# A change to a kernel

A Trainium2 kernel in raw Bass. Each change is traced through the code before it is run; then its result is given, and at the end why.

## The inputs

From the reference program:

~~~python
kernel_name = 'mk_dlrm_tower_d1_rec_r8_2ba5e7'
~~~

The reference program's inputs, by name, type and shape:

~~~text
dense_ctx: float32 [512, 16]
ids: int32 [512, 39]
tbl_0: float32 [1000, 16]
tbl_1: float32 [125000, 16]
tbl_2: float32 [1000, 16]
tbl_3: float32 [125000, 16]
tbl_4: float32 [12500, 16]
tbl_5: float32 [1000, 16]
tbl_6: float32 [125000, 16]
tbl_7: float32 [12500, 16]
tbl_8: float32 [1250, 16]
tbl_9: float32 [12500, 16]
tbl_10: float32 [125000, 16]
tbl_11: float32 [125000, 16]
tbl_12: float32 [12500, 16]
tbl_13: float32 [125000, 16]
tbl_14: float32 [1000, 16]
tbl_15: float32 [12500, 16]
tbl_16: float32 [1250, 16]
tbl_17: float32 [12500, 16]
tbl_18: float32 [1250, 16]
tbl_19: float32 [125000, 16]
tbl_20: float32 [1250, 16]
tbl_21: float32 [125000, 16]
tbl_22: float32 [125000, 16]
tbl_23: float32 [12500, 16]
tbl_24: float32 [125000, 16]
tbl_25: float32 [1250, 16]
tbl_26: float32 [1000, 16]
tbl_27: float32 [12500, 16]
tbl_28: float32 [125000, 16]
tbl_29: float32 [1250, 16]
tbl_30: float32 [125000, 16]
tbl_31: float32 [12500, 16]
tbl_32: float32 [1250, 16]
tbl_33: float32 [1250, 16]
tbl_34: float32 [1250, 16]
tbl_35: float32 [1000, 16]
tbl_36: float32 [1000, 16]
tbl_37: float32 [1000, 16]
tbl_38: float32 [125000, 16]
W_top1: float32 [272, 512]
b_top1: float32 [512]
W_top2: float32 [512, 256]
b_top2: float32 [256]
W_top3: float32 [256, 1]
L0_rec_W0: float32 [1, 1521, 128]
L0_rec_W1: float32 [1, 4992, 128]
~~~

## The kernel

This version passes the check below. Parts that the changes do not touch are left out, as marked.

~~~python
from contextlib import ExitStack
import numpy as np
import concourse.bass as bass
from concourse import mybir
ALU = mybir.AluOpType
ACT = mybir.ActivationFunctionType
F32 = mybir.dt.float32
F32R = mybir.dt.float32r
BF16 = mybir.dt.bfloat16
I32 = mybir.dt.int32
P = 128
FIELDS = 39
DIM = 16
BATCH = 512
HALF = 20
UNIT = 64
UNITS = BATCH // UNIT
BLOCK = 32
BLOCKS = BATCH // BLOCK
GROUP = 128
GROUPS = BATCH // GROUP
COLS = BLOCK * DIM
SUB = P // DIM
SUBS = BLOCK // SUB
WIDE = FIELDS + 1
TILES = 6
LEFT = FIELDS * (FIELDS + 1) // 2 - TILES * P
QUAD = 32
H1, H2 = 512, 256
def first_of_pair():
    return [p % FIELDS for p in range(P)]
def pair_tiles():
    first = first_of_pair()
# ... lines 34 to 38 left out
        open_fields.sort(key=lambda i: (need[i], i))
# ... lines 40 to 50 left out
    for _ in range(TILES):
        tiles.append([partners[i].pop() for i in first])
    return tiles
def part_row(field, part):
    return 64 * (field // HALF) + part * HALF + field % HALF
def selections():
# ... lines 57 to 59 left out
    for n, fields in enumerate(tiles):
# ... lines 61 to 68 left out
        for part in range(3):
# ... lines 70 to 72 left out
    first, none = first_of_pair(), FIELDS * FIELDS
    ij = np.full((TILES + 1, P), none)
    ji = np.full((TILES + 1, P), none)
    for t, second in enumerate(pair_tiles()):
        for p, (i, j) in enumerate(zip(first, second)):
            ij[t, p] = i * FIELDS + j
            if i != j:
                ji[t, p] = j * FIELDS + i
    for quadrant in range(4):
        for i in range(LEFT):
            ij[TILES, QUAD * quadrant + i] = i * FIELDS + i
    return ij, ji
def build(nc, table, ids, w0_ij, w0_ji, w1, sel, back, ident, dense, wt1, bt1, wt2, bt2, wt3, out):
    ctx = ExitStack()
    with ctx:
        def sb(name, shape, dt=F32):
            return ctx.enter_context(nc.sbuf_tensor(name, shape, dt))
        def bank(name, shape=(P, COLS), dt=F32):
            return ctx.enter_context(nc.psum_tensor(name, list(shape), dt))
        def sem(name):
            return ctx.enter_context(nc.semaphore(name))
        NPROD, NPART = 4, 6
        WARM_AFTER, WARM = 12, 26
        ids_sb = sb("ids_sb", [P, UNITS + 1, HALF], I32)
        rows = sb("rows", [P, UNITS, HALF], I32)
        gathered = sb("gathered", [P, 2, HALF, DIM])
        rest = sb("rest", [P, HALF, DIM])
        parts = sb("parts", [P, 2, DIM, 64], BF16)
        turned = sb("turned", [P, 2, UNIT * DIM], BF16)
        sel_f = sb("sel_f", [P, TILES + 2, P])
        sel_sb = sb("sel_sb", [P, TILES + 2, P], BF16)
# ... lines 104 to 111 left out
        first = sb("first", [P, 2, COLS])
# ... lines 113 to 117 left out
        x1 = sb("x1", [P, COLS])
        turned_hi = sb("turned_hi", [P, 2, SUBS, P], F32R)
        turned_lo = sb("turned_lo", [P, 2, SUBS, P], F32R)
        columns = sb("columns", [P, 2, UNIT // SUB, 2, WIDE], F32R)
        diag = sb("diag", [P, 2, SUBS, 2, SUB * WIDE], F32R)
        dots = sb("dots", [P, 2, WIDE, GROUP])
        w1_sb = sb("w1_sb", [P, FIELDS, P])
        dense_sb = sb("dense_sb", [P, GROUPS, DIM])
        dense_t = sb("dense_t", [DIM, BATCH])
        wt1_sb = sb("wt1_sb", [P, 2, H1])
        wtd_sb = sb("wtd_sb", [DIM, H1])
# ... lines 129 to 132 left out
        z2 = sb("z2", [P, GROUP])
# ... lines 134 to 138 left out
        sums = [bank(f"sums{i}") for i in range(2)]
        ring = [bank(f"ring{i}") for i in range(2)]
        tower = bank("tower")
# ... lines 142 to 144 left out
        w1_in = sem("w1_in")
        ring_low = sem("ring_low")
        tower_in = sem("tower_in")
        ready = sem("ready")
        zeroed = sem("zeroed")
        rows_ready = sem("rows_ready")
        nearly_in = sem("nearly_in")
# ... lines 152 to 154 left out
        ring_full = sem("ring_full")
        ring_drained = sem("ring_drained")
# ... lines 157 to 165 left out
        square_used = sem("square_used")
        sums_stored = sem("sums_stored")
        diag_in = [sem(f"diag_in{i}") for i in range(2)]
        tower_full = sem("tower_full")
        tower_drained = sem("tower_drained")
        stored = sem("stored")
        LATE = 1
        steps = [0, 1, 2, 3, "S", 4, 5]
        copy_order = [("first", 0), ("second", 0, 0), ("second", 0, 1), ("second", 0, 2)]
        copies_before = {}
        for k in range(BLOCKS):
            late = k == LATE
            for step, new in ((0, [("second", k, 3)]),
                              (1, [("squares", k), ("second", k, 4)]),
                              (2, [("first", k + 1)] * (not late) + [("second", k, 5)]),
                              (3, [("second", k + 1, 0)] * (not late)),
                              (4, [("first", k + 1), ("second", k + 1, 0)] if late else [("second", k + 1, 1)]),
                              (5, [("second", k + 1, 1)] * late + [("second", k + 1, 2)])):
                copies_before[k, step] = [x for x in new if x[1] < BLOCKS]
                copy_order += copies_before[k, step]
        copy_no = {what: n for n, what in enumerate(copy_order)}
        ring_order = [("dense", 0), ("field", 0, 0), ("field", 0, 1), ("columns", 0)]
        ring_after = {}
        for k in range(BLOCKS + 1):
            late = k == LATE
            fields, columns_of = [("field", k // 2 + 1, 0), ("field", k // 2 + 1, 1)], [("columns", k // 2 + 1)]
            for step, new in ((0, fields * (not late)),
                              (1, [("x1", k - 1)]),
                              (3, [("dot", k - 1, 0)]),
                              ("S", [("dot", k - 1, 1)] + fields * late),
                              (4, [("dot", k - 1, 2)] + columns_of * (not late)),
                              (5, [("dot", k - 1, 3)] + columns_of * late)):
                ring_after[k, step] = [x for x in new if (k > 0 if x[0] in ("x1", "dot") else k % 2 and k < BLOCKS - 1)]
                ring_order += ring_after[k, step]
        ring_no = {what: n for n, what in enumerate(ring_order)}
        low_no = {what: n for n, what in enumerate(x for x in ring_order if x[0] in ("columns", "x1"))}
        NMLP = 4
        tower_fills, tower_stores, spread = {}, {}, {}
        for g in range(GROUPS - 1):
            k = 4 * (g + 1)
            spread[g] = 3 if g == GROUPS - 2 else 2
            fills, stores = (((2, 4), (3, 1), (3, 4), (4, 1)), ((3, 0), (3, 2), (3, 5), (4, 2)))
            if g < GROUPS - 2:
                fills, stores = (((3, 4), (4, 0), (4, 3), (4, 5)), ((3, 5), (4, 2), (4, 4), (4, 5)))
            for n, (dk, step) in enumerate(fills):
                tower_fills[k + dk, step] = (g, n)
            for n, (dk, step) in enumerate(stores):
                tower_stores[k + dk, step] = (g, n)
        def by_sub(of):
            return of[:, 0:UNIT // SUB * WIDE].rearrange("p (s i) -> p s i", i=WIDE)
        block = ctx.enter_context(nc.Block())
        @block.sync
        def _(sp):
            sp.dma_start(ids_sb[:], ids).then_inc(ids_in, 16)
            sp.dma_start(sel_f[:], sel).then_inc(sel_in, 16)
            sp.dma_start(back_f[:], back).then_inc(sel_in, 16)
            sp.dma_start(ident_f[:], ident).then_inc(sel_in, 16)
            sp.dma_start(w0a[:], w0_ij).then_inc(w0_in, 16)
            sp.dma_start(w0b[:], w0_ji).then_inc(w0_in, 16)
            sp.dma_start(dense_sb[:], dense.rearrange("(g b) d -> b g d", b=GROUP)).then_inc(tower_in, 16)
            sp.dma_start(wt1_sb[:], wt1[0:2 * P, :].rearrange("(k p) n -> p k n", p=P)).then_inc(tower_in, 16)
            sp.dma_start(wtd_sb[:], wt1[2 * P:2 * P + DIM, :]).then_inc(tower_in, 16)
            sp.dma_start(wt2_sb[:], wt2.rearrange("(k p) n -> p k n", p=P)).then_inc(tower_in, 16)
            sp.dma_start(wt3_sb[:], wt3).then_inc(tower_in, 16)
            sp.dma_start(bt1_sb[:], bt1).then_inc(tower_in, 16)
            sp.dma_start(bt2_sb[:], bt2).then_inc(tower_in, 16)
            sp.dma_start(w1_sb[:], w1.rearrange("(i j) h -> j i h", i=FIELDS)).then_inc(w1_in, 16)
            sp.wait_ge(zeroed, 4)
            for k in range(BLOCKS):
                u, s0 = k // 2, SUBS * (k % 2)
                sp.wait_ge(ring_low, low_no["columns", u] + 1)
                if k >= 2:
                    sp.wait_ge(ring_full, ring_no["dot", k - 2, SUBS - 1] + 1)
                for b in range(SUB):
                    sp.dma_start(diag[DIM * b:DIM * b + DIM, k % 2, :, :, WIDE * b:WIDE * b + WIDE].bitcast(F32),
                                 columns[DIM * b:DIM * b + DIM, u % 2, s0:s0 + SUBS, :, :].bitcast(F32))\
                        .then_inc(diag_in[k % 2], 16)
            sp.wait_ge(tower_drained, NMLP * GROUPS)
            sp.dma_start(out.rearrange("b o -> o b"), y[:]).then_inc(stored, 16)
            sp.wait_ge(stored, 16)
        @block.gpsimd
        def _(pool):
            pool.memset(gathered[64:P, :, HALF - 1, :], 0.0).then_inc(zeroed, 1)
            pool.wait_ge(zeroed, 1)
            pool.memset(columns[:, :, :, 0, FIELDS:WIDE].bitcast(F32), 1.0).then_inc(zeroed, 1)
            pool.wait_ge(zeroed, 2)
            pool.memset(columns[:, :, :, 1, FIELDS:WIDE].bitcast(F32), 0.0).then_inc(zeroed, 1)
            pool.wait_ge(zeroed, 3)
            pool.memset(diag[:].bitcast(F32), 0.0).then_inc(zeroed, 1)
            pool.wait_ge(rows_ready, 1)
            for u in range(UNITS):
                if u >= 2:
                    pool.wait_ge(parts_ready, u - 1)
                for q in range(HALF):
                    n = P if HALF + q < FIELDS else UNIT
                    pool.indirect_dma_start(
                        gathered[0:n, u % 2, q, :], None, table,
                        bass.IndirectOffsetOnAxis(ap=rows[0:n, u, q:q + 1], axis=0)).then_inc(unit_in[u % 2], 16)
                    if (u, q) == (0, WARM_AFTER):
                        pool.memset(mark[:], 0.0).then_inc(nearly_in, 1)
        @block.vector
        def _(dve):
# ... lines 268 to 286 left out
            def split(u, step):
                g = gathered[:, u % 2, :, :].rearrange("p q d -> p d q")
                r = rest[:].rearrange("p q d -> p d q")
                high, middle, low = (parts[:, u % 2, :, HALF * n:HALF * n + HALF] for n in range(3))
                if step == 0:
                    dve.wait_ge(unit_in[u % 2], 16 * HALF * (u // 2 + 1))
                    if u == 0:
                        dve.wait_ge(zeroed, 1)
                    if u >= 2:
                        dve.wait_ge(ring_full, ring_no["field", u - 2, 1] + 1)
                    nc.vector.tensor_copy(high, g).then_inc(rest_step, 1)
                if step == 1:
                    dve.wait_ge(rest_step, 3 * u + 1)
                    nc.vector.tensor_tensor(r, g, high, ALU.subtract).then_inc(rest_step, 1)
                if step == 2:
                    dve.wait_ge(rest_step, 3 * u + 2)
                    nc.vector.tensor_copy(middle, r).then_inc(rest_step, 1)
                if step == 3:
                    dve.wait_ge(rest_step, 3 * u + 3)
                    nc.vector.tensor_tensor(low, r, middle, ALU.subtract).then_inc(parts_ready, 1)
            def product(m):
                k, t = divmod(m, TILES)
                n = copy_no["second", k, t]
                dve.wait_ge(first_ready, k + 1)
                dve.wait_ge(copied, n + 1)
                if m >= NPROD:
                    dve.wait_ge(lo_ready, m - NPROD + 1)
                nc.vector.tensor_tensor(prod[:, m % NPROD, :], first[:, k % 2, :], copies[n % 3][:], ALU.mult)\
                    .then_inc(prod_ready, 1)
            def low(m):
                dve.wait_ge(hi_ready, m + 1)
                if m >= NPART:
                    dve.wait_ge(tile_used, m - NPART + 1)
                nc.vector.tensor_tensor(prod_lo[:, m % NPART, :], prod[:, m % NPROD, :],
                                        prod_hi[:, m % NPART, :], ALU.subtract).then_inc(lo_ready, 1)
            def square_low(k):
                dve.wait_ge(square_hi, k + 1)
                half = square_parts[64:P, k % 2, :]
                nc.vector.tensor_tensor(half, square[64:P, k % 2, :], half, ALU.subtract).then_inc(square_ready, 1)
            def columns_low(u):
                n = ring_no["columns", u]
                dve.wait_ge(ring_drained, n + 1)
                if u >= 2:
                    dve.wait_ge(diag_in[1], 16 * SUB * (u - 1))
                nc.vector.tensor_tensor(columns[:, u % 2, :, 1, 0:FIELDS], by_sub(ring[n % 2])[:, :, 0:FIELDS],
                                        columns[:, u % 2, :, 0, 0:FIELDS], ALU.subtract).then_inc(ring_low, 1)
            def turned_low(k):
                n = ring_no["x1", k]
                dve.wait_ge(ring_drained, n + 1)
                if k >= 2:
                    dve.wait_ge(ring_full, ring_no["dot", k - 2, SUBS - 1] + 1)
                nc.vector.tensor_tensor(turned_lo[:, k % 2, :, :], ring[n % 2][:].rearrange("p (s h) -> p s h", h=P),
                                        turned_hi[:, k % 2, :, :], ALU.subtract).then_inc(ring_low, 1)
            def after(k, step):
                for what in ring_after.get((k, step), []):
                    if what[0] == "columns":
                        columns_low(what[1])
                    if what[0] == "x1":
                        turned_low(what[1])
            for step in range(4):
                split(0, step)
            columns_low(0)
            before = None
            product(0)
            product(1)
            for k in range(BLOCKS):
                for step in steps:
                    if step == "S":
                        square_low(k)
                    else:
                        m = TILES * k + step
                        if m + 2 < TILES * BLOCKS:
                            product(m + 2)
                        low(m)
                        if k == LATE and step in (1, 2):
                            split(1, 2 * (step - 1))
                            split(1, 2 * (step - 1) + 1)
                        if k % 2 == 0 and 0 < k < BLOCKS - 2 and step >= 4:
                            split(k // 2 + 1, 2 * (step - 4))
                            split(k // 2 + 1, 2 * (step - 4) + 1)
                    if before:
                        after(*before)
                    before = (k, step)
            after(*before)
            for step in steps:
                after(BLOCKS, step)
        @block.scalar
        def _(act):
            def store_field(u, half):
                n = ring_no["field", u, half]
                act.wait_ge(ring_full, n + 1)
                p0 = 64 * half
                if u >= 2 and half == 0:
                    act.wait_ge(copied, max(copy_no["second", 2 * u - 3, TILES - 1], copy_no["squares", 2 * u - 3]) + 1)
                    act.wait_ge(ring_full, ring_no["columns", u - 2] + 1)
                src = ring[n % 2][:].bitcast(BF16)[p0:p0 + 64, :].rearrange("p (d b) -> p b d", d=DIM)
                nc.scalar.copy(turned[p0:p0 + 64, u % 2, :].rearrange("p (b d) -> p b d", d=DIM), src)\
                    .then_inc(ring_drained, 1)
            def store_columns(u):
                n = ring_no["columns", u]
                act.wait_ge(ring_full, n + 1)
                if u >= 2:
                    act.wait_ge(diag_in[1], 16 * SUB * (u - 1))
                nc.scalar.copy(columns[:, u % 2, :, 0, 0:FIELDS], by_sub(ring[n % 2])[:, :, 0:FIELDS])\
                    .then_inc(ring_drained, 1)
            def store_first(k):
                n = copy_no["first", k]
                act.wait_ge(copied, n + 1)
                if k >= 2:
                    act.wait_ge(prod_ready, TILES * (k - 1))
                nc.scalar.copy(first[:, k % 2, :], copies[n % 3][:]).then_inc(first_ready, 1)
            def high(m):
                act.wait_ge(prod_ready, m + 1)
                if m >= NPART:
                    act.wait_ge(tile_used, m - NPART + 1)
                    act.wait_ge(lo_ready, m - NPART + 1)
                nc.scalar.copy(prod_hi[:, m % NPART, :], prod[:, m % NPROD, :]).then_inc(hi_ready, 1)
            def square_both(k):
                n = copy_no["squares", k]
                act.wait_ge(copied, n + 1)
                if k >= 2:
                    act.wait_ge(square_ready, k - 1)
                    act.wait_ge(square_used, k - 1)
                nc.scalar.activation(square[:, k % 2, :], copies[n % 3][:], ACT.Square).then_inc(squared, 1)
                act.wait_ge(squared, k + 1)
                nc.scalar.copy(square_parts[:, k % 2, :], square[:, k % 2, :]).then_inc(square_hi, 1)
            def store_x1(k):
                act.wait_ge(tile_used, TILES * (k + 1))
                if k:
                    act.wait_ge(ring_full, ring_no["x1", k - 1] + 1)
                nc.scalar.copy(x1[:], sums[k % 2][:]).then_inc(sums_stored, 1)
            def store_turned(k):
                n = ring_no["x1", k]
                act.wait_ge(ring_full, n + 1)
                if k >= 2:
                    act.wait_ge(ring_full, ring_no["dot", k - 2, SUBS - 1] + 1)
                nc.scalar.copy(turned_hi[:, k % 2, :, :], ring[n % 2][:].rearrange("p (s h) -> p s h", h=P))\
                    .then_inc(ring_drained, 1)
            def store_dots(k, s):
                n = ring_no["dot", k, s]
                g, at = divmod(k * BLOCK + s * SUB, GROUP)
                act.wait_ge(ring_full, n + 1)
                if g >= 2 and at == 0:
                    act.wait_ge(tower_full, NMLP * (g - 2) + 2)
                nc.scalar.copy(dots[:, g % 2, :, at:at + SUB].rearrange("p i b -> p b i"),
                               ring[n % 2][:, 0:SUB * WIDE].rearrange("p (b i) -> p b i", i=WIDE))\
                    .then_inc(ring_drained, 1)
            def tower_step(g, step):
                act.wait_ge(tower_full, NMLP * g + step + 1)
                if step == 0:
                    last = nc.scalar.copy(z2[:], tower[:, 0:GROUP])
                if step == 1:
                    for n in range(H1 // P):
                        last = nc.scalar.activation(h1[:, n, :], tower[:, GROUP * n:GROUP * n + GROUP], ACT.Relu,
                                                    bias=bt1_sb[:, n:n + 1])
                if step == 2:
                    for n in range(H2 // P):
                        last = nc.scalar.activation(h2[:, n, :], tower[:, GROUP * n:GROUP * n + GROUP], ACT.Relu,
                                                    bias=bt2_sb[:, n:n + 1])
                if step == 3:
                    last = nc.scalar.copy(y[:, GROUP * g:GROUP * g + GROUP], tower[0:1, 0:GROUP])
                last.then_inc(tower_drained, 1)
            act.wait_ge(ring_full, 1)
            nc.scalar.copy(dense_t[:], ring[0][0:DIM, :]).then_inc(ring_drained, 1)
            store_field(0, 0)
            store_field(0, 1)
            store_first(0)
            store_columns(0)
            def after(k, step):
                if step == 5 and k < BLOCKS:
                    store_x1(k)
                for what in copies_before.get((k, step), []):
                    if what[0] == "first" and k != LATE:
                        store_first(what[1])
                    if what[0] == "squares":
                        square_both(what[1])
                for what in ring_after[k, step] if (k, step) in ring_after else []:
                    {"field": store_field, "columns": store_columns, "x1": store_turned, "dot": store_dots}[what[0]](*what[1:])
                if (k, step) == (LATE, "S"):
                    store_first(k + 1)
                if (k, step) in tower_stores:
                    tower_step(*tower_stores[k, step])
            high(0)
            high(1)
            for k in range(BLOCKS):
                for step in steps:
                    if step != "S" and TILES * k + step + 2 < TILES * BLOCKS:
                        high(TILES * k + step + 2)
                    after(k, step)
            for step in steps:
                after(BLOCKS, step)
            for step in range(NMLP):
                tower_step(GROUPS - 1, step)
        @block.tensor
        def _(pe):
            def free_ring(n):
                if n >= 2:
                    was = ring_order[n - 2]
                    if was in low_no:
                        pe.wait_ge(ring_low, low_no[was] + 1)
                    else:
                        pe.wait_ge(ring_drained, n - 1)
            def turn_dense():
                pe.wait_ge(tower_in, 16 * 7)
                pe.wait_ge(ready, 4)
                for g in range(GROUPS):
                    mm = pe.transpose(ring[0][0:DIM, GROUP * g:GROUP * g + GROUP], dense_sb[:, g, :], ident_f[:])
                mm.then_inc(ring_full, 1)
            def turn_fields(u, half):
                n = ring_no["field", u, half]
                pe.wait_ge(parts_ready, u + 1)
                free_ring(n)
                p0 = 64 * half
                to = ring[n % 2][:].bitcast(BF16)
                for d in range(DIM):
                    mm = pe.transpose(to[p0:p0 + 64, UNIT * d:UNIT * d + UNIT], parts[p0:p0 + 64, u % 2, d, :],
                                      ident_b[p0:p0 + 64, p0:p0 + 64])
                mm.then_inc(ring_full, 1)
            def fields_by_column(u):
                pe.wait_ge(ring_drained, ring_no["field", u, 1] + 1)
                n = ring_no["columns", u]
                free_ring(n)
                for s in range(UNIT // SUB):
                    mm = pe.matmul(ring[n % 2][:, WIDE * s:WIDE * s + WIDE], turned[:, u % 2, P * s:P * s + P], back_sb[:],
                                   start=True, stop=True)
                mm.then_inc(ring_full, 1)
            def copy_rows(what):
                n = copy_no[what]
                kind, k = what[0:2]
                e = {"first": 0, "second": 1 + what[-1], "squares": TILES + 1}[kind]
                if kind == "first":
                    pe.wait_ge(ring_drained, ring_no["field", k // 2, 1] + 1)
                if n >= 3:
                    was = copy_order[n - 3]
                    if was[0] == "first":
                        pe.wait_ge(first_ready, was[1] + 1)
                    elif was[0] == "second":
                        pe.wait_ge(prod_ready, TILES * was[1] + was[2] + 1)
                    else:
                        pe.wait_ge(squared, was[1] + 1)
                at = COLS * (k % 2)
                pe.matmul(copies[n % 3][:], sel_sb[:, e, :], turned[:, k // 2 % 2, at:at + COLS],
                          start=True, stop=True).then_inc(copied, 1)
            def add_tile(k, t):
                m = TILES * k + t
                if t == 0 and k >= 2:
                    pe.wait_ge(sums_stored, k - 1)
                pe.wait_ge(lo_ready, m + 1)
                hi, lo = prod_hi[:, m % NPART, :], prod_lo[:, m % NPART, :]
                to = sums[k % 2][:]
                pe.matmul(to, w0_hi[:, t, :], hi, start=(t == 0), stop=False)
                pe.matmul(to, w0_hi[:, t, :], lo, start=False, stop=False)
                pe.matmul(to, w0_lo[:, t, :], hi, start=False, stop=(t == TILES - 1)).then_inc(tile_used, 1)
            def add_squares(k):
                pe.wait_ge(square_ready, k + 1)
                pe.matmul(sums[k % 2][:], w0_hi[:, TILES, :], square_parts[:, k % 2, :], start=False, stop=False)\
                    .then_inc(square_used, 1)
            def turn_x1(k):
                pe.wait_ge(sums_stored, k + 1)
                n = ring_no["x1", k]
                free_ring(n)
                for s in range(SUBS):
                    mm = pe.transpose(ring[n % 2][:, P * s:P * s + P], x1[:, P * s:P * s + P], ident_f[:])
                mm.then_inc(ring_full, 1)
            def dot(k, s):
                n = ring_no["dot", k, s]
                pe.wait_ge(ring_low, low_no["x1", k] + 1)
                pe.wait_ge(diag_in[k % 2], 16 * SUB * (k // 2 + 1))
                free_ring(n)
                to = ring[n % 2][:, 0:SUB * WIDE]
                hi, lo = turned_hi[:, k % 2, s, :], turned_lo[:, k % 2, s, :]
                pe.matmul(to, hi, diag[:, k % 2, s, 0, :], start=True, stop=False)
                pe.matmul(to, hi, diag[:, k % 2, s, 1, :], start=False, stop=False)
                pe.matmul(to, lo, diag[:, k % 2, s, 0, :], start=False, stop=True).then_inc(ring_full, 1)
            def second_layer(g, i0, i1):
                for i in range(i0, min(i1, FIELDS)):
                    if i == 0:
                        pe.wait_ge(w1_in, 16)
                        if g:
                            pe.wait_ge(tower_drained, NMLP * g)
                        pe.wait_ge(ring_drained, ring_no["dot", 4 * g + 3, SUBS - 1] + 1)
                    mm = pe.matmul(tower[:, 0:GROUP], w1_sb[:, i, :], dots[:, g % 2, i, :],
                                   start=(i == 0), stop=(i == FIELDS - 1))
                    if i == FIELDS - 1:
                        mm.then_inc(tower_full, 1)
            def tower_step(g, step):
                pe.wait_ge(tower_drained, NMLP * g + step)
                if step == 1:
                    if g == 0:
                        pe.wait_ge(ring_drained, 1)
                    for n in range(H1 // P):
                        to, cols = tower[:, GROUP * n:GROUP * n + GROUP], slice(P * n, P * n + P)
                        pe.matmul(to, wt1_sb[:, 0, cols], dots[:, g % 2, FIELDS, :], start=True, stop=False)
                        pe.matmul(to, wt1_sb[:, 1, cols], z2[:], start=False, stop=False)
                        mm = pe.matmul(to, wtd_sb[:, cols], dense_t[:, GROUP * g:GROUP * g + GROUP],
                                       start=False, stop=True)
                if step == 2:
                    for n in range(H2 // P):
                        for j in range(H1 // P):
                            mm = pe.matmul(tower[:, GROUP * n:GROUP * n + GROUP], wt2_sb[:, j, P * n:P * n + P],
                                           h1[:, j, :], start=(j == 0), stop=(j == H1 // P - 1))
                if step == 3:
                    for j in range(H2 // P):
                        mm = pe.matmul(tower[0:1, 0:GROUP], wt3_sb[:, j:j + 1], h2[:, j, :],
                                       start=(j == 0), stop=(j == H2 // P - 1))
                mm.then_inc(tower_full, 1)
            turn_dense()
            pe.wait_ge(nearly_in, 1)
            for _ in range(WARM):
                pe.matmul(tower[:], sel_sb[:, 0, :], sel_sb[:, 0:COLS // P, :], start=True, stop=True)
            turn_fields(0, 0)
            turn_fields(0, 1)
            for what in copy_order[:4]:
                copy_rows(what)
            fields_by_column(0)
            pe.wait_ge(ready, 9)
            fill = {"field": turn_fields, "columns": fields_by_column, "x1": turn_x1, "dot": dot}
            for k in range(BLOCKS + 1):
                g, kk = divmod(k, GROUP // BLOCK)
                for n, step in enumerate(steps):
                    for what in copies_before.get((k, step), []):
                        copy_rows(what)
                    if k < BLOCKS:
                        if step == "S":
                            add_squares(k)
                        else:
                            add_tile(k, step)
                    for what in ring_after.get((k, step), []):
                        fill[what[0]](*what[1:])
                    if g and kk and k < BLOCKS:
                        at = spread[g - 1] * (len(steps) * (kk - 1) + n)
                        second_layer(g - 1, at, at + spread[g - 1])
                    if tower_fills.get((k, step), (0, 0))[1]:
                        tower_step(*tower_fills[k, step])
            second_layer(GROUPS - 1, 0, FIELDS)
            for step in (1, 2, 3):
                tower_step(GROUPS - 1, step)
def kernel(dense_ctx, ids, W_top1, b_top1, W_top2, b_top2, W_top3, L0_rec_W0, L0_rec_W1, **tables):
    import concourse.bacc as bacc
    from concourse.bass_utils import run_bass_kernel_spmd
    tabs = [np.asarray(tables[f"tbl_{i}"]) for i in range(FIELDS)]
    starts = np.cumsum([0] + [t.shape[0] for t in tabs])[:FIELDS]
    indices = np.zeros((2, UNIT, UNITS + 1, HALF), np.int32)
    for f, n in ((0, HALF), (1, FIELDS - HALF)):
        of = np.asarray(ids)[:, HALF * f:HALF * f + n]
        indices[f, :, :UNITS, :n] = of.reshape(UNITS, UNIT, n).transpose(1, 0, 2)
        indices[f, :, UNITS, :n] = starts[HALF * f:HALF * f + n]
    sel, back = selections()
    ij, ji = pair_rows()
    w0 = np.concatenate([np.asarray(L0_rec_W0)[0], np.zeros((1, P), np.float32)])
    arrays = {
        "table": np.concatenate(tabs),
        "ids": indices.reshape(P, UNITS + 1, HALF),
        "w0_ij": np.ascontiguousarray(w0[ij.T]),
        "w0_ji": np.ascontiguousarray(w0[ji.T]),
        "w1": np.asarray(L0_rec_W1)[0],
        "sel": sel,
        "back": back,
        "ident": np.eye(P, dtype=np.float32),
        "dense": np.asarray(dense_ctx),
        "wt1": np.asarray(W_top1),
        "bt1": np.ascontiguousarray(np.asarray(b_top1).reshape(-1, P).T),
        "wt2": np.asarray(W_top2),
        "bt2": np.ascontiguousarray(np.asarray(b_top2).reshape(-1, P).T),
        "wt3": np.ascontiguousarray(np.asarray(W_top3).reshape(-1, P).T),
    }
    nc = bacc.Bacc("TRN2", target_bir_lowering=False, num_devices=1)
    args = {n: nc.dram_tensor(n, a.shape, mybir.dt.from_np(a.dtype), kind="ExternalInput").ap() for n, a in arrays.items()}
    out = nc.dram_tensor("out", (BATCH, 1), F32, kind="ExternalOutput").ap()
    build(nc, **args, out=out)
    return run_bass_kernel_spmd(nc, [arrays], core_ids=[0]).results[0]["out"]
~~~

## The check

Each version is built for the chip and then run in the instruction-level simulator with its race detector on. The run must end, and the outputs must be finite and agree with the reference within bounds. A version can fail by a data race, a semaphore race, a deadlock, NaN or inf, wrong values, a read of memory that it has not written, or a refusal by the build. The simulator fills memory that was never written with NaN and refuses most reads of bytes that still belong to an earlier tile. The race detector takes semaphore waits and drains, with what follows from them, as order. Queue order serves between TensorE's matmuls and transposes, except in the row-tile case below; on another engine it does not order a compute instruction's write after an earlier compute instruction's read, whatever the distance. It also counts as data races, when nothing orders them, two engines on one PSUM bank and 32-partition quadrant, reads included; two matmuls from different row tiles of one tiling mode into one bank and quadrant; and two Pool instructions in which different Q7 cores both read or both write the same 16 partitions, the cores being counted from each operand's start partition. A wait on an engine's compute instruction covers its earlier compute instructions. Most reads of SBUF or PSUM bytes last written under another tensor's name are refused, padding included.

## Change 1, to the kernel above

~~~diff
--- before.py
+++ after.py
@@ -82,6 +82,81 @@
         for i in range(LEFT):
             ij[TILES, QUAD * quadrant + i] = i * FIELDS + i
     return ij, ji
+NMLP = 4
+STEPS = TILES + 1
+PRM = dict(SPOS=4, D=3, DS=3, DA=4, CL=5, CR=0.5, X=1, D0=3, DD=1, F=7, C=2.4, FG=0.1, HA=2, FA=0.4, SA=3, XS=0.3,
+           EA=0.0, PA=2, LA=0, QA=0.2, TL=1.0, CO=1.0, SP=10.0, SD=0.5, Z0=7.2, ZR=2.0, T1=30.0, T2=31.5, T3=33.0, ET=1.0,
+           ZL=3.0, TG=2.0, NPROD=4, NPART=6, WARM_AFTER=12, WARM=0)
+def orders(p=PRM):
+    def tile_at(k, t):
+        return STEPS * k + (t if t < p["SPOS"] else t + 1)
+    pe, act, dve = [], [], []
+    pe += [(-100, ("dense", 0)), (-99, ("warm",)), (-98, ("field", 0, 0)), (-97, ("field", 0, 1)), (-50, ("columns", 0))]
+    act += [(-100, ("dense", 0)), (-98, ("field", 0, 0)), (-97, ("field", 0, 1)), (-50, ("columns", 0))]
+    dve += [(-98 + s / 10, ("split", 0, s)) for s in range(4)] + [(-50, ("columns", 0))]
+    for k in range(BLOCKS):
+        squares_at = STEPS * k + p["SPOS"]
+        first_key = STEPS * k - p["DA"]
+        floor = STEPS * k - p["CL"] if k % 2 == 0 and k else -90
+        first_key = max(first_key, floor)
+        if k == 0:
+            first_key = -90
+        pe.append((first_key - 0.5, ("first", k)))
+        act.append((first_key - 0.5 + p["FA"], ("first", k)))
+        new = [(tile_at(k, t) - p["D"], ("second", k, t)) for t in range(TILES)] + [(squares_at - p["DS"], ("squares", k))]
+        new.sort(key=lambda x: x[0])
+        for j, (key, what) in enumerate(new):
+            pe.append((max(key, floor + p["CR"] * (j + 1), first_key + 0.01 * (j + 1)) - 0.49, what))
+        for t in range(TILES):
+            n = tile_at(k, t)
+            pe.append((n, ("tile", k, t)))
+            act.append((n - p["HA"], ("high", k * TILES + t)))
+            dve.append((n - p["PA"] - 0.01, ("product", k * TILES + t)))
+            dve.append((n - p["LA"], ("low", k * TILES + t)))
+        pe.append((squares_at, ("sum_squares", k)))
+        act.append((squares_at - p["SA"], ("squares", k)))
+        dve.append((squares_at - p["QA"], ("squares", k)))
+        base = STEPS * (k + 1)
+        act.append((base - 1 + p["XS"], ("sums", k)))
+        pe.append((base + p["X"] + 0.1, ("x1", k)))
+        act.append((base + p["X"] + 0.1 + p["EA"], ("x1", k)))
+        dve.append((base + p["X"] + 0.1 + p["TL"], ("x1", k)))
+        for s_ in range(SUBS):
+            at = base + p["D0"] + p["DD"] * s_ + 0.2
+            pe.append((at, ("dot", k, s_)))
+            act.append((at + p["EA"], ("dot", k, s_)))
+    for u in range(1, UNITS):
+        base = STEPS * 2 * u
+        for h in range(2):
+            pe.append((base - p["F"] + 0.3 + p["FG"] * h, ("field", u, h)))
+            act.append((base - p["F"] + 0.3 + p["FG"] * h + p["EA"], ("field", u, h)))
+        pe.append((base - p["C"] + 0.4, ("columns", u)))
+        act.append((base - p["C"] + 0.4 + p["EA"], ("columns", u)))
+        dve.append((base - p["C"] + 0.4 + p["CO"], ("columns", u)))
+        dve += [(base - p["SP"] + p["SD"] * s_, ("split", u, s_)) for s_ in range(4)]
+    for g in range(GROUPS):
+        base = STEPS * 4 * (g + 1)
+        if g < GROUPS - 2:
+            rate, at = p["ZR"], (p["T1"], p["T2"], p["T3"])
+        elif g == GROUPS - 2:
+            rate, at = p["ZL"], (p["Z0"] + 39 / p["ZL"] + 1.0, p["Z0"] + 39 / p["ZL"] + 1.0 + p["TG"], p["Z0"] + 39 / p["ZL"] + 1.0 + 2 * p["TG"])
+        else:
+            rate, at = 10, (100, 101, 102)
+            pe += [(base + 90 + i / 10, ("layer2", g, i)) for i in range(FIELDS)]
+            act += [(base + 99, ("tower", g, 0))]
+        if g < GROUPS - 1:
+            pe += [(base + p["Z0"] + i / rate, ("layer2", g, i)) for i in range(FIELDS)]
+            act.append((base + p["Z0"] + FIELDS / rate + p["ET"], ("tower", g, 0)))
+        for n, a in enumerate(at):
+            for part in range(4):
+                if n == 0:
+                    pe.append((base + a - (3 - part) * 0.4, ("tower", g, 1, part)))
+            if n:
+                pe.append((base + a, ("tower", g, n + 1, 0)))
+            act.append((base + a + p["ET"], ("tower", g, n + 1)))
+    def order(items):
+        return [what for _, what in sorted(items, key=lambda x: x[0])]
+    return order(pe), order(act), order(dve)
 def build(nc, table, ids, w0_ij, w0_ji, w1, sel, back, ident, dense, wt1, bt1, wt2, bt2, wt3, out):
     ctx = ExitStack()
     with ctx:
@@ -91,8 +166,8 @@
             return ctx.enter_context(nc.psum_tensor(name, list(shape), dt))
         def sem(name):
             return ctx.enter_context(nc.semaphore(name))
-        NPROD, NPART = 4, 6
-        WARM_AFTER, WARM = 12, 26
+        NPROD, NPART, WARM_AFTER, WARM = PRM["NPROD"], PRM["NPART"], PRM["WARM_AFTER"], PRM["WARM"]
+        pe_order, act_order, dve_order = orders(PRM)
         ids_sb = sb("ids_sb", [P, UNITS + 1, HALF], I32)
         rows = sb("rows", [P, UNITS, HALF], I32)
         gathered = sb("gathered", [P, 2, HALF, DIM])
@@ -169,48 +244,11 @@
         tower_full = sem("tower_full")
         tower_drained = sem("tower_drained")
         stored = sem("stored")
-        LATE = 1
-        steps = [0, 1, 2, 3, "S", 4, 5]
-        copy_order = [("first", 0), ("second", 0, 0), ("second", 0, 1), ("second", 0, 2)]
-        copies_before = {}
-        for k in range(BLOCKS):
-            late = k == LATE
-            for step, new in ((0, [("second", k, 3)]),
-                              (1, [("squares", k), ("second", k, 4)]),
-                              (2, [("first", k + 1)] * (not late) + [("second", k, 5)]),
-                              (3, [("second", k + 1, 0)] * (not late)),
-                              (4, [("first", k + 1), ("second", k + 1, 0)] if late else [("second", k + 1, 1)]),
-                              (5, [("second", k + 1, 1)] * late + [("second", k + 1, 2)])):
-                copies_before[k, step] = [x for x in new if x[1] < BLOCKS]
-                copy_order += copies_before[k, step]
+        copy_order = [x for x in pe_order if x[0] in ("first", "second", "squares")]
         copy_no = {what: n for n, what in enumerate(copy_order)}
-        ring_order = [("dense", 0), ("field", 0, 0), ("field", 0, 1), ("columns", 0)]
-        ring_after = {}
-        for k in range(BLOCKS + 1):
-            late = k == LATE
-            fields, columns_of = [("field", k // 2 + 1, 0), ("field", k // 2 + 1, 1)], [("columns", k // 2 + 1)]
-            for step, new in ((0, fields * (not late)),
-                              (1, [("x1", k - 1)]),
-                              (3, [("dot", k - 1, 0)]),
-                              ("S", [("dot", k - 1, 1)] + fields * late),
-                              (4, [("dot", k - 1, 2)] + columns_of * (not late)),
-                              (5, [("dot", k - 1, 3)] + columns_of * late)):
-                ring_after[k, step] = [x for x in new if (k > 0 if x[0] in ("x1", "dot") else k % 2 and k < BLOCKS - 1)]
-                ring_order += ring_after[k, step]
+        ring_order = [x for x in pe_order if x[0] in ("dense", "field", "columns", "x1", "dot")]
         ring_no = {what: n for n, what in enumerate(ring_order)}
         low_no = {what: n for n, what in enumerate(x for x in ring_order if x[0] in ("columns", "x1"))}
-        NMLP = 4
-        tower_fills, tower_stores, spread = {}, {}, {}
-        for g in range(GROUPS - 1):
-            k = 4 * (g + 1)
-            spread[g] = 3 if g == GROUPS - 2 else 2
-            fills, stores = (((2, 4), (3, 1), (3, 4), (4, 1)), ((3, 0), (3, 2), (3, 5), (4, 2)))
-            if g < GROUPS - 2:
-                fills, stores = (((3, 4), (4, 0), (4, 3), (4, 5)), ((3, 5), (4, 2), (4, 4), (4, 5)))
-            for n, (dk, step) in enumerate(fills):
-                tower_fills[k + dk, step] = (g, n)
-            for n, (dk, step) in enumerate(stores):
-                tower_stores[k + dk, step] = (g, n)
         def by_sub(of):
             return of[:, 0:UNIT // SUB * WIDE].rearrange("p (s i) -> p s i", i=WIDE)
         block = ctx.enter_context(nc.Block())
@@ -337,39 +375,9 @@
                     dve.wait_ge(ring_full, ring_no["dot", k - 2, SUBS - 1] + 1)
                 nc.vector.tensor_tensor(turned_lo[:, k % 2, :, :], ring[n % 2][:].rearrange("p (s h) -> p s h", h=P),
                                         turned_hi[:, k % 2, :, :], ALU.subtract).then_inc(ring_low, 1)
-            def after(k, step):
-                for what in ring_after.get((k, step), []):
-                    if what[0] == "columns":
-                        columns_low(what[1])
-                    if what[0] == "x1":
-                        turned_low(what[1])
-            for step in range(4):
-                split(0, step)
-            columns_low(0)
-            before = None
-            product(0)
-            product(1)
-            for k in range(BLOCKS):
-                for step in steps:
-                    if step == "S":
-                        square_low(k)
-                    else:
-                        m = TILES * k + step
-                        if m + 2 < TILES * BLOCKS:
-                            product(m + 2)
-                        low(m)
-                        if k == LATE and step in (1, 2):
-                            split(1, 2 * (step - 1))
-                            split(1, 2 * (step - 1) + 1)
-                        if k % 2 == 0 and 0 < k < BLOCKS - 2 and step >= 4:
-                            split(k // 2 + 1, 2 * (step - 4))
-                            split(k // 2 + 1, 2 * (step - 4) + 1)
-                    if before:
-                        after(*before)
-                    before = (k, step)
-            after(*before)
-            for step in steps:
-                after(BLOCKS, step)
+            for what in dve_order:
+                {"split": split, "columns": columns_low, "product": product, "low": low,
+                 "squares": square_low, "x1": turned_low}[what[0]](*what[1:])
         @block.scalar
         def _(act):
             def store_field(u, half):
@@ -446,37 +454,13 @@
                 if step == 3:
                     last = nc.scalar.copy(y[:, GROUP * g:GROUP * g + GROUP], tower[0:1, 0:GROUP])
                 last.then_inc(tower_drained, 1)
-            act.wait_ge(ring_full, 1)
-            nc.scalar.copy(dense_t[:], ring[0][0:DIM, :]).then_inc(ring_drained, 1)
-            store_field(0, 0)
-            store_field(0, 1)
-            store_first(0)
-            store_columns(0)
-            def after(k, step):
-                if step == 5 and k < BLOCKS:
-                    store_x1(k)
-                for what in copies_before.get((k, step), []):
-                    if what[0] == "first" and k != LATE:
-                        store_first(what[1])
-                    if what[0] == "squares":
-                        square_both(what[1])
-                for what in ring_after[k, step] if (k, step) in ring_after else []:
-                    {"field": store_field, "columns": store_columns, "x1": store_turned, "dot": store_dots}[what[0]](*what[1:])
-                if (k, step) == (LATE, "S"):
-                    store_first(k + 1)
-                if (k, step) in tower_stores:
-                    tower_step(*tower_stores[k, step])
-            high(0)
-            high(1)
-            for k in range(BLOCKS):
-                for step in steps:
-                    if step != "S" and TILES * k + step + 2 < TILES * BLOCKS:
-                        high(TILES * k + step + 2)
-                    after(k, step)
-            for step in steps:
-                after(BLOCKS, step)
-            for step in range(NMLP):
-                tower_step(GROUPS - 1, step)
+            def store_dense(_):
+                act.wait_ge(ring_full, 1)
+                nc.scalar.copy(dense_t[:], ring[0][0:DIM, :]).then_inc(ring_drained, 1)
+            for what in act_order:
+                {"dense": store_dense, "field": store_field, "columns": store_columns, "first": store_first,
+                 "high": high, "squares": square_both, "sums": store_x1, "x1": store_turned,
+                 "dot": store_dots, "tower": tower_step}[what[0]](*what[1:])
         @block.tensor
         def _(pe):
             def free_ring(n):
@@ -486,7 +470,7 @@
                         pe.wait_ge(ring_low, low_no[was] + 1)
                     else:
                         pe.wait_ge(ring_drained, n - 1)
-            def turn_dense():
+            def turn_dense(_):
                 pe.wait_ge(tower_in, 16 * 7)
                 pe.wait_ge(ready, 4)
                 for g in range(GROUPS):
@@ -529,6 +513,8 @@
                           start=True, stop=True).then_inc(copied, 1)
             def add_tile(k, t):
                 m = TILES * k + t
+                if t == 0:
+                    pe.wait_ge(ready, 9)
                 if t == 0 and k >= 2:
                     pe.wait_ge(sums_stored, k - 1)
                 pe.wait_ge(lo_ready, m + 1)
@@ -558,28 +544,28 @@
                 pe.matmul(to, hi, diag[:, k % 2, s, 0, :], start=True, stop=False)
                 pe.matmul(to, hi, diag[:, k % 2, s, 1, :], start=False, stop=False)
                 pe.matmul(to, lo, diag[:, k % 2, s, 0, :], start=False, stop=True).then_inc(ring_full, 1)
-            def second_layer(g, i0, i1):
-                for i in range(i0, min(i1, FIELDS)):
-                    if i == 0:
-                        pe.wait_ge(w1_in, 16)
-                        if g:
-                            pe.wait_ge(tower_drained, NMLP * g)
-                        pe.wait_ge(ring_drained, ring_no["dot", 4 * g + 3, SUBS - 1] + 1)
-                    mm = pe.matmul(tower[:, 0:GROUP], w1_sb[:, i, :], dots[:, g % 2, i, :],
-                                   start=(i == 0), stop=(i == FIELDS - 1))
-                    if i == FIELDS - 1:
-                        mm.then_inc(tower_full, 1)
-            def tower_step(g, step):
+            def second_layer(g, i):
+                if i == 0:
+                    pe.wait_ge(w1_in, 16)
+                    if g:
+                        pe.wait_ge(tower_drained, NMLP * g)
+                    pe.wait_ge(ring_drained, ring_no["dot", 4 * g + 3, SUBS - 1] + 1)
+                mm = pe.matmul(tower[:, 0:GROUP], w1_sb[:, i, :], dots[:, g % 2, i, :],
+                               start=(i == 0), stop=(i == FIELDS - 1))
+                if i == FIELDS - 1:
+                    mm.then_inc(tower_full, 1)
+            def tower_step(g, step, part):
                 pe.wait_ge(tower_drained, NMLP * g + step)
                 if step == 1:
-                    if g == 0:
+                    if g == 0 and part == 0:
                         pe.wait_ge(ring_drained, 1)
-                    for n in range(H1 // P):
-                        to, cols = tower[:, GROUP * n:GROUP * n + GROUP], slice(P * n, P * n + P)
-                        pe.matmul(to, wt1_sb[:, 0, cols], dots[:, g % 2, FIELDS, :], start=True, stop=False)
-                        pe.matmul(to, wt1_sb[:, 1, cols], z2[:], start=False, stop=False)
-                        mm = pe.matmul(to, wtd_sb[:, cols], dense_t[:, GROUP * g:GROUP * g + GROUP],
-                                       start=False, stop=True)
+                    to, cols = tower[:, GROUP * part:GROUP * part + GROUP], slice(P * part, P * part + P)
+                    pe.matmul(to, wt1_sb[:, 0, cols], dots[:, g % 2, FIELDS, :], start=True, stop=False)
+                    pe.matmul(to, wt1_sb[:, 1, cols], z2[:], start=False, stop=False)
+                    mm = pe.matmul(to, wtd_sb[:, cols], dense_t[:, GROUP * g:GROUP * g + GROUP],
+                                   start=False, stop=True)
+                    if part < H1 // P - 1:
+                        return
                 if step == 2:
                     for n in range(H2 // P):
                         for j in range(H1 // P):
@@ -590,37 +576,18 @@
                         mm = pe.matmul(tower[0:1, 0:GROUP], wt3_sb[:, j:j + 1], h2[:, j, :],
                                        start=(j == 0), stop=(j == H2 // P - 1))
                 mm.then_inc(tower_full, 1)
-            turn_dense()
-            pe.wait_ge(nearly_in, 1)
-            for _ in range(WARM):
-                pe.matmul(tower[:], sel_sb[:, 0, :], sel_sb[:, 0:COLS // P, :], start=True, stop=True)
-            turn_fields(0, 0)
-            turn_fields(0, 1)
-            for what in copy_order[:4]:
-                copy_rows(what)
-            fields_by_column(0)
-            pe.wait_ge(ready, 9)
-            fill = {"field": turn_fields, "columns": fields_by_column, "x1": turn_x1, "dot": dot}
-            for k in range(BLOCKS + 1):
-                g, kk = divmod(k, GROUP // BLOCK)
-                for n, step in enumerate(steps):
-                    for what in copies_before.get((k, step), []):
-                        copy_rows(what)
-                    if k < BLOCKS:
-                        if step == "S":
-                            add_squares(k)
-                        else:
-                            add_tile(k, step)
-                    for what in ring_after.get((k, step), []):
-                        fill[what[0]](*what[1:])
-                    if g and kk and k < BLOCKS:
-                        at = spread[g - 1] * (len(steps) * (kk - 1) + n)
-                        second_layer(g - 1, at, at + spread[g - 1])
-                    if tower_fills.get((k, step), (0, 0))[1]:
-                        tower_step(*tower_fills[k, step])
-            second_layer(GROUPS - 1, 0, FIELDS)
-            for step in (1, 2, 3):
-                tower_step(GROUPS - 1, step)
+            def warm_up():
+                if WARM:
+                    pe.wait_ge(nearly_in, 1)
+                for _ in range(WARM):
+                    pe.matmul(tower[:], sel_sb[:, 0, :], sel_sb[:, 0:COLS // P, :], start=True, stop=True)
+            for what in pe_order:
+                if what[0] in ("first", "second", "squares"):
+                    copy_rows(what)
+                else:
+                    {"dense": turn_dense, "warm": warm_up, "field": turn_fields, "columns": fields_by_column,
+                     "tile": add_tile, "sum_squares": add_squares, "x1": turn_x1, "dot": dot,
+                     "layer2": second_layer, "tower": tower_step}[what[0]](*what[1:])
 def kernel(dense_ctx, ids, W_top1, b_top1, W_top2, b_top2, W_top3, L0_rec_W0, L0_rec_W1, **tables):
     import concourse.bacc as bacc
     from concourse.bass_utils import run_bass_kernel_spmd
~~~

### Trace

1. Hunks in order.
 - `orders(p=PRM)`: builds PE, ACT and DVE issue lists by sorting on a numeric key. It touches no memory itself.
 - `NPROD, NPART, WARM_AFTER, WARM`: now 4, 6, 12, 0. Slot counts are unchanged and the warm-up matmuls on bank `tower` are gone.
 - `copy_order`, `ring_order`: now filtered from `pe_order`. They set the `copies` slot n % 3, the `ring` bank n % 2 and the counts on `copied`, `ring_full`, `ring_drained`, `ring_low`.
 - Vector: `for what in dve_order`.
 - Scalar: `for what in act_order`, with `store_dense`.
 - Tensor: `wait_ge(ready, 9)` moves into `add_tile`; `second_layer` handles one i; `tower_step` handles one `part` of step 1; the `nearly_in` wait is conditional.

2. Are the ring drains in the order of the fills? Offsets from 7k on PE: field 0.3 and 0.4 (odd k), `x1` of k-1 at 1.1, `dot` of k-1 at 3.2, 4.2, 5.2, 6.2, columns near 5.0 (odd k). `EA=0.0` gives ACT the same keys, and no two ring items share one. The start is dense, field, field, columns on both. So `ring_drained` reaching n+1 still names item n. On DVE, columns (+1) and x1 (+1) keep their relative order: 14u-4.9, 14u-1, 14u+2.1. This closes.

3. Copies. `("first", k)` is at 7k-4.5, seconds at 7k-3.49, -2.49, -1.49, -0.49, 1.51, 2.51, squares at 0.51. For k=0, first is at -90.5 and the seconds are as above. The order begins first0, (0,0), (0,1), (0,2), (0,3). Each fill waits for the consumer named by `copy_order[n - 3]`, so the slots follow the new order.

4. Removed waits. `ready` ≥ 9 used to stand before `("second", 0, 3)`, which reads `sel_sb[:, 4, :]`; now it stands at tile (0,0), after it. Could that copy run before its selection exists? It has n=4 and was=(0,0), so PE waits `prod_ready` ≥ 1, a DVE product issued after the DVE prefix. The prefix lines are left out; the printed blocks of the other engines contain no `ready` increment, so the prefix appears to own it, and a wait on product 0 covers earlier DVE work. No fault follows from the printed lines. The `nearly_in` wait guarded only the warm-up, now zero trips.

5. Product and low parts. For T = `tile_at`, product is at T-2.01, high at T-2, low at T, tile at T. First trip: product 0 at -2.01, high 0 at -2, low 0 at 0, tile 0 at 0. `product(m)` needs `low(m-4)`, at least 4 earlier in key; `high(m)` needs tile m-6, 7 earlier. Tile waits low at the same key, and low waits only for earlier ones. No cycle here.

6. Sums and squares. ACT sums(k) at 7k+6.3 needs tile (k,5) at PE key 7k+6. PE x1(k) is at 7(k+1)+1.1, after it. ACT squares at 7k+1 follow the copy at 0.51; DVE squares at 3.8; PE sum at 4. Every producer has the smaller key, provided PE is not held by something else at those keys.

7. The tower is the remaining place where PE waits for ACT. PE: `pe.wait_ge(tower_drained, NMLP * g + step)`; ACT raises it with `last.then_inc(tower_drained, 1)`.
 g=0, base 28: layer2 runs at 35.2 to 54.2, ACT step 0 at 28+7.2+19.5+1=55.7. PE step 1 parts are at 56.8, 57.2, 57.6, 58. ACT step 1 at 59, PE step 2 at 59.5, ACT at 60.5, PE step 3 at 61, ACT at 62; next layer2 at 63.2. Every producer is earlier. g=1, base 56, has the same offsets: fine.

8. g=2 takes the `elif` branch: base = 7·4·3 = 84, rate = ZL = 3. Last layer2 key: 84+7.2+38/3 = 103.87.
 ACT `("tower", 2, 0)`: `base + p["Z0"] + FIELDS / rate + p["ET"]` = 84+7.2+13+1 = 105.2.
 `at[0]` = 7.2+13+1 = 21.2, and `base + a - (3 - part) * 0.4` gives PE parts 104.0, 104.4, 104.8, 105.2.
 So PE part 0 stands at 104.0 and waits `tower_drained` ≥ 4·2+1 = 9, which only the ACT item at 105.2 provides. By then groups 0 and 1 have given 8. Does ACT have to pass anything before 105.2 that needs PE beyond 104.0?

9. ACT items between 104 and 105.2: `dot` with k=13, s=3 has base = 7·14 = 98 and key 98+3+3+0.2 = 104.2. On ACT `store_dots(13, 3)` executes `act.wait_ge(ring_full, n + 1)`. On PE `("dot", 13, 3)` is also at 104.2, after tower part 0 at 104.0. The gap of 0.2 is far above float rounding.
 `ring_full` is raised only by PE, one per ring item in order, so its value stays at n while PE stands at part 0. ACT therefore never gets past `store_dots(13, 3)`, never reaches `("tower", 2, 0)`, and `tower_drained` stays at 8. PE stands on 9. The cycle is closed: PE waits for ACT, ACT waits for PE. Each engine has its own in-order instruction stream, as the Trainium skill's architecture page describes (own sequencer and program counter, synchronised only through semaphores), so neither later item can be taken first. PE's LDWEIGHTS pull-ahead does not run MATMULs out of order.

10. Could another engine break it? DVE, SP and Pool never increment `ring_full` or `tower_drained`. The last group g=3, at base+90 and later, is not reached.

11. Anything met before that? The `tower` bank between g=0 and g=1 is guarded by `tower_drained` ≥ 4g at i=0. The reuse of `dots` at g=2 waits `tower_full` ≥ 2 at key 66.2, with the part 3 fill at 58. The split ops keep their `rest_step` waits; split 1 runs at 4 to 5.5, field 1 at 7.3. The `sums` bank waits `sums_stored`. Nothing fails earlier on these lines.

12. Weighing: the cycle in steps 8 and 9 needs no particular timing; it follows from the two issue orders alone. The forecast is that the run stops near block 14 with PE on `tower_drained` ≥ 9 and ACT on `ring_full` for dot (13,3), a deadlock. The only residual doubt is a race in unseen lines met earlier.

Verdict before the run: it deadlocks (chance of passing: 3 in 100).

### Result

The version deadlocked.

~~~text
DeadlockException: Deadlock detected!
simulate(): machine quiescent with 18 timeline(s) still parked — deadlock:
  Core 0: PE waits for ACT, ACT waits for PE.
  Core 0: PE is stuck at I-4077 (Matmult, kernel.py:563): tower_drained (Sem130) is 8 and must be >= 9. ACT I-2360 (TensorCopy, kernel.py:445) would add 1, but comes 5 instructions after I-2351, where ACT is stuck; 7 more instructions would add to it.
  Core 0: ACT is stuck at I-2351 (TensorCopy, kernel.py:439): ring_full (Sem114) is 94 and must be >= 95. PE I-4085 (Matmult, kernel.py:546) would add 1, but comes 6 instructions after I-4077, where PE is stuck; 10 more instructions would add to it.
  Core 0: DVE is stuck at I-1542 (EventSemaphore, just before kernel.py:352): copied (Sem116) is 124 and must be >= 125. PE I-4091 (Matmult, kernel.py:512) would add 1, but comes 10 instructions after I-4077, where PE is stuck; 3 more instructions would add to it.
  Core 0: PL is stuck at I-4290 (EventSemaphore, just after kernel.py:299): barrier_Pool_Activation_PE_DVE_SP_gather (Sem96) is 0 and must be >= 4. ACT I-4281 (Drain, just after kernel.py:455) would add 1, but comes 45 instructions after I-2351,
~~~

## Trying a fix

Steps 8 and 9 found it: PE holds tower part 0 of g=2 on `tower_drained`, 8 against 9, while ACT waits in `store_dots` for `ring_full`, 94 against 95. The 1.0 in the `elif` tuple is too small. Group 3 has the same key inversion, 210.8 against 211, harmlessly.

~~~diff
--- before.py
+++ after.py
@@ -140,9 +140,9 @@
             rate, at = p["ZR"], (p["T1"], p["T2"], p["T3"])
         elif g == GROUPS - 2:
-            rate, at = p["ZL"], (p["Z0"] + 39 / p["ZL"] + 1.0, p["Z0"] + 39 / p["ZL"] + 1.0 + p["TG"], p["Z0"] + 39 / p["ZL"] + 1.0 + 2 * p["TG"])
+            rate, at = p["ZL"], (p["Z0"] + 39 / p["ZL"] + 3.0, p["Z0"] + 39 / p["ZL"] + 3.0 + p["TG"], p["Z0"] + 39 / p["ZL"] + 3.0 + 2 * p["TG"])
         else:
             rate, at = 10, (100, 101, 102)
             pe += [(base + 90 + i / 10, ("layer2", g, i)) for i in range(FIELDS)]
-            act += [(base + 99, ("tower", g, 0))]
+            act += [(base + 98, ("tower", g, 0))]
         if g < GROUPS - 1:
             pe += [(base + p["Z0"] + i / rate, ("layer2", g, i)) for i in range(FIELDS)]
~~~

For g=2 the PE parts move to 106.0 through 107.2, after ACT step 0 at 105.2 and `dot` (13,3) at 104.2. Later pairs are PE 107.2, 109.2, 111.2 and ACT 108.2, 110.2, 112.2. Ties with `dot` of k=14 are harmless, since each awaited item is about 1.0 earlier. For g=3, ACT step 0 is at 210, before PE at 210.8. Counts and buffers stay. A race hidden by the early stop is the remaining risk. Chance of passing: 91 in 100.

The patched version passed the check.

The run confirms that the later PE keys for group 2 break the cycle, and no race showed behind it; the patched version was not run on a chip. The patch cures the fault and keeps the sorted orders. It gives up 2.0 in key on all three later tower steps of that group, more than the inversion needed. The move from 99 to 98 for group 3 mends a harmless inversion.

## Why change 1 failed

A PE wait for an ACT increment can end only if every PE increment that ACT's items up to that one need, directly or through another engine, stands ahead of the waiting matmul in PE's list. The rule comes from the code's waits and from the in-order streams of the architecture page. Before the change, PE's step-1 fill at `(3, 1)` followed ACT's step-0 store at `(3, 0)`. A chip would hang likewise (not run).

The trace in hindsight. The forecast was right, and steps 8 and 9 decided it; their keys recount.

Step 5 misstates two margins. For `product(m)` and `low(m-4)`, "at least 4 earlier in key" is false: 4 is the least distance between tile keys, and the DVE margin can be 1.99. For `high(m)` and tile m-6, "7 earlier" should be 5, since `high` stands 2 before its tile. Both stay positive, so its conclusion holds.

Step 4 leaned on the left-out vector prefix for `ready`. The patched version keeps that moved wait and passes, which settles the doubt for the simulator.

To carry over. When hand-written engine orders become sorted key lists, check each cross-engine wait: no item that the incrementing engine must pass up to its increment may need, directly or through another engine, an increment that the waiting engine makes only at or after the waiting instruction. Test each special branch, such as the last-but-one group, with its own numbers.
